# A change to a kernel

A Trainium2 kernel in raw Bass. Each change is traced through the code before it is run; then its result is given, and at the end why.

## The inputs

From the reference program:

~~~python
kernel_name = 'mk_cond_resid_d2_seqx_r2_2d6c65'
~~~

The reference program's inputs, by name, type and shape:

~~~text
x: float32 [16, 512, 512]
cond_1024: float32 [16, 512]
L0_cond_base_up: float32 [512, 512]
L0_cond_base_down: float32 [512, 512]
L0_cond_ln_gamma: float32 [512]
L0_cond_ln_beta: float32 [512]
L0_cond_W1: float32 [512, 512]
L0_cond_bias1: float32 [512]
L0_cond_W2: float32 [512, 16384]
L0_cond_bias2: float32 [16384]
L1_cond_Wx: float32 [512, 512]
L1_cond_Wh: float32 [512, 512]
L1_cond_b: float32 [512]
~~~

## The kernel

This version passes the check below. Parts that the changes do not touch are left out, as marked.

~~~python
from contextlib import ExitStack
import concourse.bass as bass
from concourse import mybir
P = 128
F32 = mybir.dt.float32
F32R = mybir.dt.float32r
F16 = mybir.dt.float16
U32 = mybir.dt.uint32
ALU = mybir.AluOpType
ACT = mybir.ActivationFunctionType
AX = mybir.AxisListType
RANK = 8
LN_EPS = 1e-5
PARTS = 2
H_SCALE = 2.0 ** 15
W_TOP = 2.0 ** 14
W_LEAST = 2.0 ** -26
GROUPS = 2
REPS = 2
HI, LO = 0, 1
PASSES = ((HI, HI), (HI, LO), (LO, HI))
BULK_BANKS = 6
IDLE_MM = 3
BANK_U = 0
BANK_MID = (1, 2, 3, 1)
BANK_V = 0
# ... lines 27 to 40 stand in the diff
        first, end = i, total * sum(shares[:n + 1]) / sum(shares)
        while i < len(costs) and at + costs[i] / 2 <= end:
            at += costs[i]
            i += 1
        out.append((first, i if n < len(shares) - 1 else len(costs)))
    return out
def first_items(kt):
    items = [(m, k, p) for m in range(kt - 1) for k in range(kt) for p in range(len(PASSES))]
# ... lines 49 to 60 stand in the diff
    if rank:
        items = main[0] + main[1] + low[0] + main[2][:6] + low[1] + main[2][6:] + low[2] + main[3] + low[3]
        return items
    else:
        items = main[0][:9] + main[1][:9] + main[0][9:] + main[1][9:]
    for m in range(2, kt):
        items += main[m]
    return items
# ... lines 69 to 73 left out
U_SLOT = (-2, -2, -2, -1)
V_SLOT = (10, 10, 10, 11)
MID_SLOTS = (-1, (0.6,) + (1,) * 10)
OUT_SLOTS = (11, (0.6,) + (1,) * 10)
# ... lines 78 to 88 stand in the diff
    TC = 512 // B
    NC = T // TC
    HT = KT // 2
    COLS = B * TC
    GB = B // GROUPS
    GC = GB * TC
    QUARTER = D * RANK
    W2C = P * RANK
    HALVES = 2 * 4 * KT
    HK = KT // 2
    WCOLS = W2C // COLG
    assert COLS == 512 and GB * RANK * REPS == P and NC % 2 == 0 and KT == 4 and TC == 32
    with ExitStack() as ctx:
        def sb(name, shape, dt=F32):
            return ctx.enter_context(nc.sbuf_tensor(name, shape, dt))
# ... lines 104 to 107 left out
        down_s = sb("down_s", [P, 2, KT, D], F32R)
        up_s = sb("up_s", [P, 2, KT, D], F32R)
        wx_s = sb("wx_s", [P, 2, KT, D], F32R)
        wh_s = sb("wh_s", [P, PARTS, KT, D], F16)
        a2_s = sb("a2_s", [P, KT, GROUPS, P], F32R)
        b1_s = sb("b1_s", [P, KT, GROUPS, P], F32R)
        b2_s = sb("b2_s", [P, 2, GROUPS, D], F32R)
        a1_s = sb("a1_s", [P, 2, GROUPS, D], F32R)
        RING = 4
        work = sb("work", [P, RING + 2, KT * 512])
        xw = work[:, 2:4, :].rearrange("p s (k n) -> p s k n", k=KT)
        xn = work[:, 4, :].rearrange("p (b k q) -> p b k q", b=B, k=KT)
# ... lines 120 to 126 stand in the diff
        gel = sb("gel", [P, 2, COLS])
        both = sb("both", [P // 2, COLS])
        rank = sb("rank", [P // 2, COLS])
        rank_s = sb("rank_s", [P, COLS], F32R)
        mask = sb("mask", [P // 2, COLS], U32)
        mask_b = sb("mask_b", [P, 2, GB])
        mask_i = sb("mask_i", [P, GB], U32)
        ident = sb("ident", [P, P])
# ... lines 135 to 139 left out
        z0s = sb("z0s", [P, KT, B])
        wmax = sb("wmax", [P, 3])
        top = sb("top", [1, 2])
        exp_bits = sb("exp_bits", [1, 1])
        top_i = sb("top_i", [1, 1], U32)
        sc1 = sb("sc1", [1, 3])
        ones = sb("ones", [1, P])
# ... lines 147 to 153 stand in the diff
        ln = sb("ln", [B, 8])
        cT = sb("cT", [P, KT, B])
        h_rep = sb("h_rep", [P, KT, GROUPS, REPS, GB])
        vT = sb("vT", [P, 4, KT])
        bias2T = sb("bias2T", [P, 4, KT, RANK])
        fac = sb("fac", [P, 2, GROUPS, REPS, GB, RANK])
        rec = psum("rec", [P, 2, 512])
        R = [rec[:, f, 0:HT * (PARTS + 1) * B].rearrange("p (m j b) -> p m j b", m=HT, j=PARTS + 1) for f in range(2)]
        bulk = psum("bulk", [P, BULK_BANKS, 512])
        Z0 = rec[:, 1, 0:KT * B].rearrange("p (k b) -> p k b", k=KT)
# ... lines 164 to 169 left out
        ring_in = [sem(f"ring_in{i}") for i in range(RING)]
        wh_in = sem("wh_in")
        x_in = [sem(f"x_in{k}") for k in range(KT)]
        y_out = sem("y_out")
        pool_set = sem("pool_set")
# ... lines 175 to 178 left out
        h0_mm = sem("h0_mm")
# ... lines 180 to 182 left out
        hT_mm = sem("hT_mm")
        hT_done = sem("hT_done")
        z0_done = sem("z0_done")
        up_tr = sem("up_tr")
        up_split = sem("up_split")
        w_hi = sem("w_hi")
        w_split = sem("w_split")
        wmax_done = sem("wmax_done")
        wmax_tr = sem("wmax_tr")
        sc1_done = sem("sc1_done")
        scl_mm = sem("scl_mm")
        scl_done = sem("scl_done")
        wh_hi = sem("wh_hi")
        wh_split = sem("wh_split")
        fac_hi = sem("fac_hi")
        up_hi = sem("up_hi")
        row_mm = sem("row_mm")
# ... lines 200 to 208 left out
        out_mm = sem("out_mm")
        xw_mm = sem("xw_mm")
# ... lines 211 to 215 left out
        rank_sum = sem("rank_sum")
# ... lines 217 to 221 left out
        x1_done = sem("x1_done")
        x1hi_done = sem("x1hi_done")
        x1lo_done = sem("x1lo_done")
        xw_done = sem("xw_done")
# ... lines 226 to 229 left out
        xw_placed = sem("xw_placed")
        sum_done = sem("sum_done")
        w2_v = w2.rearrange("(k p) n -> p k n", p=P)
# ... lines 233 to 239 stand in the diff
            e = W2_ENTRY + i
# ... lines 241 to 246 stand in the diff
            q, dt = W2_TILES[n]
            if q in (1, 2):
                return (fac[:, n % 2, :, 0].rearrange("p g b r -> p g (b r)"),
                        (b1_s if q == 1 else a2_s)[:, dt].rearrange("p g (s n) -> p s g n", s=2))
            return (turned(n).rearrange("p (g n) -> p g n", g=GROUPS),
                    (a1_s if q == 0 else b2_s)[:, :, :, dt * P:(dt + 1) * P])
        def need(eng, s, n):
            if not isinstance(n, int) or n > 0:
                eng.wait_ge(s, n)
# ... lines 256 to 261 left out
        def stage_plan(items, by_slot):
            ends = {max(i for i, it in enumerate(items) if it[0] == m): m for m in range(KT)}
            starts = {min(i for i, it in enumerate(items) if it[0] == m): m for m in range(KT)}
            at = {m: next(r for r, part in by_slot.items() if i in part) for i, m in ends.items()}
            return items, by_slot, starts, ends, at
        def plan(rank, first, shares):
            items = dense_items(KT, rank)
# ... lines 269 to 284 left out
        STEADY = {"u": U_SLOT, "v": V_SLOT, "mid": plan(True, *MID_SLOTS), "out": plan(True, *OUT_SLOTS),
                  "xw": plan(False, *XW_SLOTS)}
        STEADY = follow(STEADY, X1LO_SLOT)
        def at_slots(items, slots, sizes):
            by_slot, a = {}, 0
            for r, size in zip(slots, sizes):
                by_slot[r] = range(by_slot[r].start if r in by_slot else a, a + size)
# ... lines 292 to 306 stand in the diff
            return [m for m in range(KT) if at[m] == t]
        def run_chunks(dense_slot, chunk, ahead):
            for r in ahead:
                dense_slot(1, r)
# ... lines 311 to 313 left out
        def _(sp):
            sp.dma_start(cn[:, 0, :], cond).then_inc(cond_in, 16)
            sp.dma_start(w1_f, w1.rearrange("(k p) n -> p k n", p=P)).then_inc(w1_in, 16)
            def load(e):
                if e - RING == UP_ENTRY:
                    sp.wait_ge(up_tr, KT)
                elif e - RING == DOWN_ENTRY:
                    sp.wait_ge(w_split, 1)
                elif e - RING == WX_ENTRY:
                    sp.wait_ge(w_split, 2)
                elif e - RING >= W2_ENTRY:
                    f = e - RING - W2_ENTRY
                    sp.wait_ge(row_mm, f + 1 if e - RING < WX_ENTRY else f)
                if e in (UP_ENTRY, DOWN_ENTRY, WX_ENTRY):
                    w = {UP_ENTRY: up, DOWN_ENTRY: down, WX_ENTRY: wx}[e]
                    src, kt = w.rearrange("(k p) n -> p k n", p=P), KT
                else:
                    i = e - W2_ENTRY - (e > WX_ENTRY)
                    q, dt = W2_TILES[i // 2]
                    c0 = q * QUARTER + dt * W2C
                    src, kt = w2_v[:, i % 2 * HK:(i % 2 + 1) * HK, c0:c0 + W2C], HK
                sp.dma_start(work[:, e % RING, :].rearrange("p (k n) -> p k n", k=kt),
                             src).then_inc(ring_in[e % RING], 16)
# ... lines 337 to 350 stand in the diff
                    load_x(c, k)
            def store_y(c, quarters):
                for k in range(KT):
                    sp.wait_ge(y_done, c * KT + k + 1)
                    for i in quarters:
                        move_y(sp, c, k, i)
# ... lines 357 to 363 left out
            sp.wait_ge(y_out, IN_OUT * NC)
        @block.gpsimd
        def _(pool):
            nc.gpsimd.memset(ident[:], 0.0).then_inc(pool_set, 1)
            nc.gpsimd.memset(mask_b[:], 1.0).then_inc(pool_set, 1)
            pool.wait_ge(pool_set, 2)
            nc.gpsimd.affine_select(out=ident[:], in_=ident[:], compare_op=ALU.not_equal, fill=1.0, base=0,
                                    pattern=[[-1, P]], channel_multiplier=1).then_inc(pool_set, 1)
            for rep in range(REPS):
                m = mask_b[:, rep, :]
                base = -rep * GB * RANK
                nc.gpsimd.affine_select(out=m, in_=m, compare_op=ALU.is_ge, fill=0.0, base=base,
                                        pattern=[[-RANK, GB]], channel_multiplier=1).then_inc(pool_set, 1)
                pool.wait_ge(pool_set, 4 + 2 * rep)
                nc.gpsimd.affine_select(out=m, in_=m, compare_op=ALU.is_ge, fill=0.0, base=RANK - 1 - base,
                                        pattern=[[RANK, GB]], channel_multiplier=-1).then_inc(pool_set, 1)
            for c in range(NC):
                pool.wait_ge(x1lo_done, (c + 1) * KT)
                for t in range(TC):
                    pool.wait_ge(h_done, 2 * (c * TC + t) + 2)
                    xs = x1[c % 3].rearrange("p k (b t) -> p k b t", t=TC)[:, :, :, t]
                    nc.gpsimd.tensor_tensor(xs, xs, hf[:, t % 4], ALU.add).then_inc(sum_done, 1)
        @block.scalar
        def _(act):
            for v, vec in enumerate((gamma, beta, bias1, b)):
                act.dma_start(vecs[v * KT:(v + 1) * KT, :], vec.rearrange("(k p) -> k p", p=P)).then_inc(vec_in, 16)
            act.wait_ge(ln_chain, 5)
            nc.scalar.activation(ln[:, 4:5], ln[:, 3:4], ACT.Sqrt).then_inc(sqrt_done, 1)
            nc.scalar.activation(seen[0:B], ln[:, 3:4], ACT.Gelu)
# ... lines 393 to 400 stand in the diff
                for r in range(REPS):
                    last = nc.scalar.activation(h_rep[:, m, :, r, :], bulk[:, BANK_W1, m * B:(m + 1) * B].rearrange(
                        "p (g b) -> p g b", g=GROUPS), ACT.Gelu, bias=vT[:, 2, m:m + 1])
# ... lines 404 to 411 stand in the diff
                src, dst = factor_views(n)
                if W2_TILES[n][0] in (0, 3):
                    act.wait_ge(fac_tr, turned_count(n))
                nc.scalar.copy(dst[:, HI], src).then_inc(fac_hi, 1)
            def row_copy(n):
# ... lines 417 to 419 left out
                nc.scalar.copy(wrow[:, n % 2, :], bulk[:, BANK_ROW + n % 2, 0:WCOLS]).then_inc(row_done, 1)
            def place(n, f):
                c, t = n // TC, n % TC
                if t == 0:
                    act.wait_ge(xw_done, (c + 1) * KT)
# ... lines 425 to 427 left out
            def dense_slot(n, r):
                at = sched(n)
                for k in tile_at(at["xhi"], r):
                    act.wait_ge(x_tr, n * KT + k + 1)
                    if k == 0:
                        need(act, mid_mm, n * KT)
                    nc.scalar.copy(act_x[:, HI, k], x1[n % 3][:, k]).then_inc(xhi_done, 1)
                for e, slot, mm, bank in ((0, at["ub"], u_mm, BANK_U), (1, at["vb"], v_mm, BANK_V)):
                    if r == slot:
                        act.wait_ge(mm, n + 1)
                        need(act, rank_sel, 2 * n + e)
                        nc.scalar.copy(both[:], bulk[P // 2:P, bank, :]).then_inc(rank_low, 1)
                for m in tile_at(at["gel"], r):
                    act.wait_ge(mid_mm, n * KT + m + 1)
                    need(act, mid_done, n * KT + m - 1)
                    if m == 0:
                        need(act, out_mm, n * KT)
                    nc.scalar.activation(gel[:, m % 2], bulk[:, BANK_MID[m], :], ACT.Gelu)
                    nc.scalar.activation(mid_s[:, HI, m], bulk[:, BANK_MID[m], :], ACT.Gelu).then_inc(gel_done, 1)
                for m in tile_at(at["x1hi"], r):
                    act.wait_ge(x1_done, n * KT + m + 1)
                    if m == 0:
# ... lines 450 to 468 stand in the diff
                if i == WX_HI_AT:
# ... lines 470 to 476 stand in the diff
                    n = c * TC + t
                    for f in range(2):
                        half = slice(f * HT, (f + 1) * HT)
# ... lines 480 to 495 left out
        def _(dve):
            links = {chain: 0, ln_chain: 0}
            def link(ins, s=chain):
                links[s] += 1
                ins.then_inc(s, 1)
                dve.wait_ge(s, links[s])
# ... lines 502 to 520 left out
            link(nc.vector.tensor_scalar(cn[:, 1, :], cn[:, 1, :], ln[:, 6:7], None, ALU.mult), ln_chain)
            dve.wait_ge(vec_tr, 1)
            nc.vector.tensor_copy(vT[:], bulk[:, BANK_COND, 256:256 + 4 * KT].rearrange("p (v k) -> p v k", v=4)).then_inc(vT_done, 1)
            dve.wait_ge(cond_tr, 1)
            dve.wait_ge(vT_done, 1)
            for k in range(KT):
                last = nc.vector.tensor_scalar(cT[:, k, :], bulk[:, BANK_COND, k * B:(k + 1) * B], vT[:, 0, k:k + 1],
                                               vT[:, 1, k:k + 1], ALU.mult, ALU.add)
            last.then_inc(cT_done, 1)
# ... lines 530 to 569 stand in the diff
                dve.wait_ge(fac_mm, n + 1)
                if n == 0:
                    dve.wait_ge(small_in, 64)
                if n >= 2:
                    dve.wait_ge(fac_split, n - 1)
                sums = rec[:, n % 2, 0:RANK * REPS * B]
                bias = bias2T[:, q, dt:dt + 1, :]
                if q in (1, 2):
                    out = f[:, :, 0]
                    sums = sums.rearrange("p (r g e b) -> p g e b r", r=RANK, g=GROUPS, e=REPS)[:, :, 0]
                    bias = bias.rearrange("p (o a) r -> p o a r", o=1).broadcast_to([P, GROUPS, GB, RANK])
                else:
                    out = f.rearrange("p g e b r -> p (g e b) r")
                    sums = sums.rearrange("p (r c) -> p c r", r=RANK)
                    bias = bias.broadcast_to([P, REPS * B, RANK])
                nc.vector.tensor_tensor(out, sums, bias, ALU.add).then_inc(fac_done, 1)
            def split_factor(n):
                src, dst = factor_views(n)
# ... lines 588 to 595 stand in the diff
                at = sched(n)
                for k in tile_at(at["xt"], r):
                    turn_x(n, k)
                for k in tile_at(at["xlo"], r):
                    dve.wait_ge(xhi_done, n * KT + k + 1)
                    nc.vector.tensor_tensor(act_x[:, LO, k], x1[n % 3][:, k], act_x[:, HI, k].bitcast(F32),
                                            ALU.subtract).then_inc(xlo_done, 1)
                for e, name, bank in ((0, "u", BANK_U), (1, "v", BANK_V)):
                    if r == at[name + "a"]:
                        dve.wait_ge(rank_low, 2 * n + e + 1)
                        nc.vector.tensor_tensor(both[:], both[:], bulk[0:P // 2, bank, :], ALU.add).then_inc(rank_sum, 1)
                    if r == at[name + "sel"]:
                        dve.wait_ge(rank_sum, 2 * n + e + 1)
                        nc.vector.copy_predicated(rank[:], mask[:], both[:]).then_inc(rank_sel, 1)
                        dve.wait_ge(rank_sel, 2 * n + e + 1)
                        if e == 0:
                            need(dve, out_mm, n * KT)
                        else:
                            dve.wait_ge(mid_mm, (n + 1) * KT)
                        nc.vector.tensor_copy(rank_s[0:P // 2, :], rank[:]).then_inc(rank_rnd, 1)
                    if r == at[name + "lo"]:
                        dve.wait_ge(rank_rnd, 2 * n + e + 1)
                        nc.vector.tensor_tensor(rank_s[P // 2:P, :], rank[:], rank_s[0:P // 2, :].bitcast(F32),
                                                ALU.subtract).then_inc(rank_done, 1)
                for m in tile_at(at["mlo"], r):
                    dve.wait_ge(gel_done, n * KT + m + 1)
                    nc.vector.tensor_tensor(mid_s[:, LO, m], gel[:, m % 2], mid_s[:, HI, m].bitcast(F32),
                                            ALU.subtract).then_inc(mid_done, 1)
# ... lines 624 to 641 stand in the diff
                        factor(n)
                for n in range(LAST + 1):
                    if i == 2 * n + (3 if W2_TILES[n][0] in (1, 2) else 4):
                        split_factor(n)
                if i == WH_LO_AT:
                    dve.wait_ge(wh_hi, 1)
                    nc.vector.scalar_tensor_tensor(out=wh_s[:, 1], in0=wh_f, scalar=w_scale, in1=wh_s[:, 0],
                                                   op0=ALU.mult, op1=ALU.subtract).then_inc(wh_split, 1)
# ... lines 650 to 656 stand in the diff
                    n = c * TC + t
                    for f in range(2):
                        half = slice(f * HT, (f + 1) * HT)
                        if n == 0:
                            dve.wait_ge(xw_done, KT)
                            nc.vector.tensor_tensor(z[:, half], z0s[:, half], xw[:, 0].rearrange(
                                "p k (b t) -> p k b t", t=TC)[:, half, :, 0], ALU.add).then_inc(z_done, 1)
                            continue
                        dve.wait_ge(rec_mm, 2 * (n - 1) + f + 1)
                        nc.vector.tensor_reduce(z[:, half], R[f].rearrange("p m j b -> p m b j"),
                                                AX.X, ALU.add).then_inc(z_done, 1)
                    for f in range(2):
                        half = slice(f * HT, (f + 1) * HT)
                        dve.wait_ge(tanh_done, 2 * n + f + 1)
                        nc.vector.tensor_scalar(hs[:, half, 0, :], hf[:, t % 4, half], H_SCALE, None,
                                                ALU.mult).then_inc(hi_done, 1)
# ... lines 673 to 676 left out
                    for k in tile_at(Y_SLOT, t) if c >= 1 else ():
                        turn_y(c - 1, k)
                    if c + 1 < NC:
                        dense_slot(c + 1, t)
                    if c + 2 < NC:
                        dense_slot(c + 2, t - TC)
            run_chunks(dense_slot, chunk, ())
            for k in range(KT):
                turn_y(NC - 1, k)
# ... lines 686 to 698 stand in the diff
                                ident[0:4 * KT, 0:4 * KT]).then_inc(vec_tr, 1)
            def first_state(m):
                for k in range(KT):
                    last = nc.tensor.matmul(Z0[:, m, :], wh_f[:, k, m * P:(m + 1) * P], h0T[:, k, :],
                                            start=(k == 0), stop=(k == KT - 1))
                return last
            pe.wait_ge(ln_chain, 10)
            pe.wait_ge(vT_done, 1)
            for k in range(KT):
# ... lines 708 to 713 stand in the diff
                for k in range(KT):
                    last = nc.tensor.matmul(bulk[:, BANK_W1, m * B:(m + 1) * B], w1_f[:, k, m * P:(m + 1) * P], cT[:, k, :],
                                            start=(k == 0), stop=(k == KT - 1))
# ... lines 717 to 727 stand in the diff
                for g in range(GROUPS):
                    last = nc.tensor.transpose(turned(n)[:, g * P:(g + 1) * P],
                                               fac[:, n % 2, g].rearrange("p e b r -> p (e b r)"), ident[:])
# ... lines 731 to 736 stand in the diff
                    pe.wait_ge(fac_split, n - 1)
                wv = wrow[:, n % 2, :].rearrange("p (d s) -> p d s", s=RANK // COLG)
                for r in range(RANK // COLG):
                    last = nc.tensor.transpose(rec[:, n % 2, r * P:(r + 1) * P], wv[:, :, r], ident[:])
                last.then_inc(fac_mm, 1)
            def row(i):
                n, half = i // 2, i % 2
                if i == 0:
                    pe.wait_ge(hT_done, 1)
                if n >= 2 and half == 0:
                    pe.wait_ge(row_done, n - 1)
                arrived(pe, w2_entry(i))
                raw = work[:, w2_entry(i) % RING, :].rearrange("p (k m j) -> p k m j", k=HK, j=COLG)
                for k in range(HK):
                    for j in range(COLG):
                        last = nc.tensor.matmul(bulk[j * SQ:(j + 1) * SQ, BANK_ROW + n % 2, 0:WCOLS],
                                                h_rep[:, half * HK + k].rearrange("p g e b -> p (g e b)"), raw[:, k, :, j],
                                                start=(half == k == 0), stop=(half == 1 and k == HK - 1),
                                                skip_group_check=True)
                last.then_inc(row_mm, 1)
            def rank_in(out_bank, fac_s, src, k):
                for g in range(GROUPS):
                    for a in (HI, LO):
                        last = nc.tensor.matmul(bulk[:, out_bank, g * GC:(g + 1) * GC], fac_s[:, k, g, :],
# ... lines 761 to 763 left out
            def dense(stage_plan, i, banks, w_s, src, rank_f, done):
                items, _, starts, ends, _ = stage_plan
                m, k, p = items[i]
                if p >= 0:
                    a, w = PASSES[p]
                    mm = nc.tensor.matmul(bulk[:, banks[m], :], w_s[:, w, k, m * P:(m + 1) * P], src[:, a, k, :],
                                          start=(i in starts), stop=(i in ends), skip_group_check=True)
                else:
                    mm = nc.tensor.matmul(bulk[:, banks[m], k * GC:(k + 1) * GC],
                                          rank_f[:, -1 - p, k, m * P:(m + 1) * P], rank_s[:, k * GC:(k + 1) * GC],
                                          start=False, stop=(i in ends), skip_group_check=True)
                if i in ends:
                    mm.then_inc(done, 1)
            def quadrant(fo, fi):
                for m in range(HT):
                    for k in range(fi * HT, (fi + 1) * HT):
                        n = fo * HT + m
                        for q in range(PARTS):
                            last = nc.tensor.matmul(R[fo][:, m, 0:PARTS, :], wh_s[:, q, k, n * P:(n + 1) * P],
# ... lines 783 to 785 left out
            def dense_slot(n, r):
                mid, out, xw_plan = sched(n)["mid"], sched(n)["out"], sched(n)["xw"]
                for k in tile_at(sched(n)["u"], r):
# ... lines 789 to 791 left out
                    last = rank_in(BANK_U, a2_s, act_x, k)
                    if k == KT - 1:
                        last.then_inc(u_mm, 1)
                for i in mid[1].get(r, ()):
                    m, k, p = mid[0][i]
# ... lines 797 to 804 stand in the diff
                        pe.wait_ge(xlo_done, k + 1)
                    if p == -1 and m == k == 0:
# ... lines 807 to 809 left out
                    dense(mid, i, BANK_MID, down_s, act_x, b2_s, mid_mm)
                for k in tile_at(sched(n)["v"], r):
# ... lines 812 to 814 left out
                    last = rank_in(BANK_V, b1_s, mid_s, k)
                    if k == KT - 1:
                        last.then_inc(v_mm, 1)
                for i in out[1].get(r, ()):
# ... lines 819 to 831 stand in the diff
                        pe.wait_ge(w_split, 2)
# ... lines 833 to 855 stand in the diff
                    last.then_inc(h0_mm, 1)
                if i == SCALE_AT:
                    pe.wait_ge(sc1_done, 1)
                    nc.tensor.matmul(bulk[:, BANK_SCALE, 0:3], ones[:], sc1[:], start=True, stop=True).then_inc(scl_mm, 1)
                dense_slot(0, i)
            def chunk(c):
                if c == 0:
                    pe.wait_ge(wh_split, 1)
                for t in range(TC):
# ... lines 865 to 899 left out
~~~

## The check

Each version is built for the chip and then run in the instruction-level simulator with its race detector on. The run must end, and the outputs must be finite and agree with the reference within bounds. A version can fail by a data race, a semaphore race, a deadlock, NaN or inf, wrong values, a read of memory that it has not written, or a refusal by the build. The simulator fills memory that was never written with NaN and refuses most reads of bytes that still belong to an earlier tile. The race detector takes semaphore waits and drains, with what follows from them, as order. Queue order serves between TensorE's matmuls and transposes, except in the row-tile case below; on another engine it does not order a compute instruction's write after an earlier compute instruction's read, whatever the distance. It also counts as data races, when nothing orders them, two engines on one PSUM bank and 32-partition quadrant, reads included; two matmuls from different row tiles of one tiling mode into one bank and quadrant; and two Pool instructions in which different Q7 cores both read or both write the same 16 partitions, the cores being counted from each operand's start partition. A wait on an engine's compute instruction covers its earlier compute instructions. Most reads of SBUF or PSUM bytes last written under another tensor's name are refused, padding included.

## Change 1, to the kernel above

~~~diff
--- before.py
+++ after.py
@@ -27,14 +27,16 @@
 BANK_OUT = (2, 3, 1, 2)
 BANK_XW = (4, 5, 1, 3)
 BANK_ROW = 4
-BANK_UP = (3, 2, 1, 3)
+FIRST_OUT = (2, 3, 1, 0)
+FIRST_XW = (4, 5, 2, 3)
+BANK_UP = (3, 2, 1)
 BANK_COND = 5
 BANK_W1 = 4
 BANK_SCALE = 0
 COLG = 4
 BANK_IDLE = 0
 SQ = 32
-WARM_MM = 12
+WARM_MM = (12, 16, 8)
 def portions(costs, shares):
     total, out, i, at = sum(costs), [], 0, 0.0
     for n in range(len(shares)):
@@ -49,12 +51,16 @@
     items += [(m, g, -1 - w) for m in range(kt - 1) for g in range(GROUPS) for w in (HI, LO)]
     items += [(kt - 1, k, p) for k in range(kt) for p in range(len(PASSES))]
     return items + [(kt - 1, g, -1 - w) for g in range(GROUPS) for w in (HI, LO)]
+def first_out_items(kt):
+    main = [[(m, k, p) for k in range(kt) for p in range(len(PASSES))] for m in range(kt)]
+    low = [[(m, g, -1 - w) for g in range(GROUPS) for w in (HI, LO)] for m in range(kt)]
+    return main[0] + main[1] + main[2] + low[0] + main[3][:6] + low[1] + main[3][6:] + low[2] + low[3]
 def first_xw_items(kt):
     def part(pair, k):
         return [(m, k, p) for m in pair for p in range(len(PASSES))]
-    early, late = (0, 1), (2, 3)
-    items = [it for pair in (early, late) for k in range(kt - 1) for it in part(pair, k)]
-    return items + part(early, kt - 1) + part(late, kt - 1)
+    early, late = (2, 3), (0, 1)
+    order = [(early, 0), (early, 1), (late, 0), (late, 1), (early, 2), (late, 2), (late, 3), (early, 3)]
+    return [it for pair, k in order for it in part(pair, k)]
 def dense_items(kt, rank):
     main = [[(m, k, p) for k in range(kt) for p in range(len(PASSES))] for m in range(kt)]
     low = [[(m, g, -1 - w) for g in range(GROUPS) for w in (HI, LO)] for m in range(kt)]
@@ -78,11 +84,10 @@
 XW_SLOTS = (22, (1,) * 8)
 Y_SLOT = (3, 4, 7, 9)
 STREAM = 40
-UP3_AT, STATE_AT, SCALE_AT = 1, 1, 2
-WH_HI_AT, WH_LO_AT = 2, 3
-WX_HI_AT, WX_LO_AT = 28, 29
-NEXT_ACT = {35: range(-21, -9), 39: range(-9, 0)}
-NEXT_DVE = {35: range(-21, -9), 39: range(-9, 0)}
+STATE_AT, WMAX_AT, SCALE_AT = 0, 1, 2
+WH_HI_AT, WH_LO_AT = 4, 12
+WX_HI_AT, WX_LO_AT = 30, 31
+NEXT_AT = {38: range(-21, -9), 39: range(-9, 0)}
 def build(nc: bass.Bass, x, cond, down, up, gamma, beta, w1, bias1, w2, bias2, wx, wh, b, y):
     B, T, D = x.shape
     KT = D // P
@@ -120,7 +125,7 @@
         yn = work[:, 2:4, :].rearrange("p s (b k q) -> p s b k q", b=B, k=KT)
         x1 = [work[:, s, :].rearrange("p (k n) -> p k n", k=KT) for s in (5, 0, 1)]
         up_f, down_f, wx_f = [work[:, s, :].rearrange("p (k n) -> p k n", k=KT) for s in range(3)]
-        wh_f = work[:, RING + 1, :].rearrange("p (k n) -> p k n", k=KT)
+        wh_f = sb("wh_f", [P, KT, D])[:]
         act_x = sb("act_x", [P, 2, KT, COLS], F32R)
         act_s = sb("act_s", [P, 2, KT, COLS], F32R)
         mid_s = sb("mid_s", [P, 2, KT, COLS], F32R)
@@ -147,7 +152,7 @@
         scl = sb("scl", [P, 3])
         w_scale, fwd, inv = scl[:, 0:1], scl[:, 1:2], scl[:, 2:3]
         bs = sb("bs", [P, KT])
-        w1_f = work[:, RING, :].rearrange("p (k n) -> p k n", k=KT)
+        w1_f = work[:, RING + 1, :].rearrange("p (k n) -> p k n", k=KT)
         wrow = sb("wrow", [P, 2, WCOLS])
         cn = gel[0:B]
         vecs = hf[0:4 * KT].rearrange("p s k b -> p (s k b)")[:, 0:P]
@@ -233,7 +238,7 @@
         W2_TILES = [(q, dt) for q in (2, 3, 1, 0) for dt in range(KT)]
         LAST = len(W2_TILES) - 1
         UP_ENTRY, DOWN_ENTRY, W2_ENTRY = 0, 1, 2
-        WX_ENTRY = HALVES + 2 - 4
+        WX_ENTRY = HALVES + 2 - 3
         def arrived(eng, e):
             eng.wait_ge(ring_in[e % RING], 16 * (e // RING + 1))
         def w2_entry(i):
@@ -241,6 +246,8 @@
             return e if e < WX_ENTRY else e + 1
         def turned(n):
             return rec[:, n % 2, 512 - GROUPS * P:512]
+        def up_bank(k):
+            return bulk[:, BANK_UP[k], :] if k < len(BANK_UP) else rec[:, 0, :]
         def turned_count(n):
             return (n % 8) - 3 if n < 8 else (n - 12) + 5
         def factor_views(n):
@@ -292,15 +299,16 @@
                 a += size
             assert a == len(items)
             return stage_plan(items, by_slot)
-        FIRST = {"u": (10,) * KT, "v": (25,) * KT,
-                 "mid": at_slots(first_items(KT), (7, 8, 9, 11, 13, 14, 17, 19, 21), (6, 6, 6, 6, 6, 6, 12, 12, 4)),
-                 "out": at_slots(first_items(KT), (23, 24, 26, 26, 27, 28, 30, 32, 33, 34, 36),
-                                 (6, 6, 6, 6, 6, 6, 4, 4, 4, 12, 4)),
-                 "xw": at_slots(first_xw_items(KT), (33, 35, 37, 37, 38, 38, 39, 39), (6,) * 8),
-                 "xt": (5, 5, 6, 6), "xhi": (5, 6, 6, 7), "xlo": (6, 6, 7, 7),
-                 "ub": 11, "ua": 12, "usel": 13, "ulo": 14, "gel": (17, 18, 19, 22), "mlo": (18, 19, 20, 22),
-                 "vb": 25, "va": 26, "vsel": 27, "vlo": 28, "x1": (31, 33, 34, 37), "x1hi": (32, 33, 34, 37),
-                 "x1lo": (32, 34, 35, 38), "xwev": (40,) * KT}
+        STEADY["out_banks"], STEADY["xw_banks"] = BANK_OUT, BANK_XW
+        FIRST = {"u": (9,) * KT, "v": (25,) * KT,
+                 "mid": at_slots(first_items(KT), (4, 5, 5, 7, 13, 15, 18, 19, 21), (6, 6, 6, 6, 6, 6, 12, 12, 4)),
+                 "out": at_slots(first_out_items(KT), (23, 24, 26, 27, 28, 29, 30, 30, 31, 32, 33, 35),
+                                 (6, 6, 6, 6, 6, 6, 4, 6, 4, 6, 4, 4)),
+                 "xw": at_slots(first_xw_items(KT), (33, 34, 35, 35, 36, 36, 38, 38), (6,) * 8),
+                 "xt": (-1, -1, -1, -1), "xhi": (-1, -1, -1, -1), "xlo": (-1, -1, -1, 1),
+                 "ub": 9, "ua": 10, "usel": 11, "ulo": 13, "gel": (18, 18, 19, 22), "mlo": (18, 19, 20, 22),
+                 "vb": 26, "va": 27, "vsel": 28, "vlo": 29, "x1": (31, 32, 34, 36), "x1hi": (31, 32, 34, 36),
+                 "x1lo": (32, 33, 35, 37), "xwev": (40,) * KT, "out_banks": FIRST_OUT, "xw_banks": FIRST_XW}
         def sched(n):
             return STEADY if n else FIRST
         def tile_at(at, t):
@@ -337,14 +345,13 @@
             def load_x(c, k):
                 for i in range(P // SQ):
                     sp.dma_start(xn[i * SQ:(i + 1) * SQ, :, k, :], rows(x, c, k)[i]).then_inc(x_in[k], 16)
-            for e in range(HALVES + 3):
+            load(UP_ENTRY)
+            for k in range(KT):
+                load_x(0, k)
+            load(DOWN_ENTRY)
+            sp.dma_start(wh_f, wh.rearrange("(k p) n -> p k n", p=P)).then_inc(wh_in, 16)
+            for e in range(W2_ENTRY, HALVES + 3):
                 load(e)
-                if e == DOWN_ENTRY:
-                    sp.dma_start(wh_f, wh.rearrange("(k p) n -> p k n", p=P)).then_inc(wh_in, 16)
-                if e == RING - 1:
-                    sp.wait_ge(hT_mm, 1)
-                    for k in range(KT):
-                        load_x(0, k)
             def next_x(c):
                 for k in range(KT):
                     sp.wait_ge(x_tr, (c - 1) * KT + k + 1)
@@ -393,8 +400,6 @@
             for q in range(4):
                 act.dma_start(bias2T[:, q], bias2[q * QUARTER:(q + 1) * QUARTER].rearrange(
                     "(k p r) -> p k r", p=P, r=RANK)).then_inc(small_in, 16)
-            arrived(act, DOWN_ENTRY)
-            nc.scalar.copy(down_s[:, HI], down_f).then_inc(w_hi, 1)
             act.wait_ge(hT_mm, 1)
             act.wait_ge(vT_done, 1)
             for m in range(KT):
@@ -404,8 +409,8 @@
             last.then_inc(hT_done, 1)
             def up_high(k):
                 act.wait_ge(up_tr, k + 1)
-                nc.scalar.copy(up_s[:, HI, k], bulk[:, BANK_UP[k], :]).then_inc(up_hi, 1)
-            for k in range(KT - 1):
+                nc.scalar.copy(up_s[:, HI, k], up_bank(k)).then_inc(up_hi, 1)
+            for k in range(KT):
                 up_high(k)
             def factor_high(n):
                 act.wait_ge(fac_done, n + 1)
@@ -450,19 +455,22 @@
                         need(act, xw_mm, n * KT)
                     nc.scalar.copy(act_s[:, HI, m], x1[n % 3][:, m]).then_inc(x1hi_done, 1)
                 for m in tile_at(at["xwev"], r):
+                    if n == 0 and m % 2:
+                        continue
                     act.wait_ge(xw_mm, n * KT + m + 1)
                     if m == 0:
                         need(act, y_out, IN_OUT * (n - 1))
-                    nc.scalar.activation(xw[:, n % 2, m], bulk[:, BANK_XW[m], :], ACT.Identity,
+                    nc.scalar.activation(xw[:, n % 2, m], bulk[:, at["xw_banks"][m], :], ACT.Identity,
                                          bias=bs[:, m:m + 1], scale=fwd).then_inc(xw_done, 1)
+            dense_slot(0, -1)
+            arrived(act, DOWN_ENTRY)
+            nc.scalar.copy(down_s[:, HI], down_f).then_inc(w_hi, 1)
             for i in range(STREAM + 1):
                 if i % 2 and i < HALVES:
                     row_copy(i // 2)
                 for n in range(LAST + 1):
                     if i == 2 * n + 3:
                         factor_high(n)
-                if i == UP3_AT:
-                    up_high(KT - 1)
                 if i == WH_HI_AT:
                     act.wait_ge(scl_done, 1)
                     nc.scalar.activation(wh_s[:, 0], wh_f, ACT.Identity, scale=w_scale).then_inc(wh_hi, 1)
@@ -470,7 +478,7 @@
                     arrived(act, WX_ENTRY)
                     nc.scalar.copy(wx_s[:, HI], wx_f).then_inc(w_hi, 1)
                 dense_slot(0, i)
-                for r in NEXT_ACT.get(i, ()):
+                for r in NEXT_AT.get(i, ()):
                     dense_slot(1, r)
             def chunk(c):
                 for t in range(TC):
@@ -530,40 +538,13 @@
             def split_weight(n, src, dst):
                 dve.wait_ge(w_hi, n + 1)
                 nc.vector.tensor_tensor(dst[:, LO], src, dst[:, HI].bitcast(F32), ALU.subtract).then_inc(w_split, 1)
-            split_weight(0, down_f, down_s)
-            dve.wait_ge(wh_in, 16)
-            w_rows = wh_f.rearrange("p k n -> p (k n)")
-            link(nc.vector.tensor_reduce(wmax[:, 0:1], w_rows, AX.X, ALU.max))
-            link(nc.vector.tensor_reduce(wmax[:, 1:2], w_rows, AX.X, ALU.min))
-            nc.vector.scalar_tensor_tensor(out=wmax[:, 2:3], in0=wmax[:, 1:2], scalar=-1.0, in1=wmax[:, 0:1],
-                                           op0=ALU.mult, op1=ALU.max).then_inc(wmax_done, 1)
             def split_up(k):
-                src = bulk[:, BANK_UP[k], :]
+                src = up_bank(k)
                 dve.wait_ge(up_hi, k + 1)
                 nc.vector.tensor_tensor(up_s[:, LO, k], src, up_s[:, HI, k].bitcast(F32),
                                         ALU.subtract).then_inc(up_split, 1)
-            for k in range(KT - 1):
+            for k in range(KT):
                 split_up(k)
-            dve.wait_ge(wmax_tr, 1)
-            link(nc.vector.tensor_reduce(top[:, 0:1], bulk[0:1, BANK_SCALE, 0:P], AX.X, ALU.max))
-            link(nc.vector.tensor_scalar(top[:, 1:2], top[:, 0:1], W_LEAST, None, ALU.max))
-            link(nc.vector.tensor_tensor(top_i[:], top[:, 1:2].bitcast(U32), exp_bits[:].bitcast(U32),
-                                         ALU.bitwise_and))
-            link(nc.vector.tensor_scalar(sc1[:, 2:3], top_i[:].bitcast(F32), 1 / (W_TOP * H_SCALE), None, ALU.mult))
-            link(nc.vector.reciprocal(sc1[:, 1:2], sc1[:, 2:3]))
-            nc.vector.tensor_scalar(sc1[:, 0:1], sc1[:, 1:2], 1 / H_SCALE, None, ALU.mult).then_inc(sc1_done, 1)
-            dve.wait_ge(pool_set, 7)
-            link(nc.vector.tensor_tensor(mask_i[:], mask_b[:, 0, :], mask_b[:, 1, :], ALU.add))
-            mv = mask[:].rearrange("p (g b t) -> p g b t", g=GROUPS, t=TC)
-            for g in range(GROUPS):
-                nc.vector.tensor_copy(mv[:, g], mask_i[0:P // 2, :].rearrange("p (b o) -> p b o", o=1)
-                                      .broadcast_to([P // 2, GB, TC]))
-            dve.wait_ge(scl_mm, 1)
-            link(nc.vector.tensor_copy(scl[:], bulk[:, BANK_SCALE, 0:3]))
-            nc.vector.tensor_scalar(bs[:], vT[:, 3, :], fwd, None, ALU.mult).then_inc(scl_done, 1)
-            dve.wait_ge(h0_mm, 1)
-            nc.vector.tensor_scalar(z0s[:], Z0, fwd, None, ALU.mult).then_inc(z0_done, 1)
-            split_up(KT - 1)
             def factor(n):
                 q, dt = W2_TILES[n]
                 f = fac[:, n % 2]
@@ -588,8 +569,8 @@
                 dve.wait_ge(fac_hi, n + 1)
                 nc.vector.tensor_tensor(dst[:, LO], src, dst[:, HI].bitcast(F32), ALU.subtract).then_inc(fac_split, 1)
             def turn_x(n, k):
-                if n == 0:
-                    dve.wait_ge(wh_split, 1)
+                if n == 0 and k == 0:
+                    dve.wait_ge(hT_mm, 1)
                 dve.wait_ge(x_in[k], IN_OUT // KT * (n + 1))
                 nc.vector.transpose(x1[n % 3][:, k].rearrange("p (b t) -> p b t", t=TC), xn[:, :, k, :]).then_inc(x_tr, 1)
             def dense_slot(n, r):
@@ -624,18 +605,50 @@
                 for m in tile_at(at["x1"], r):
                     dve.wait_ge(out_mm, n * KT + m + 1)
                     nc.vector.scalar_tensor_tensor(out=x1[n % 3][:, m], in0=x1[n % 3][:, m], scalar=2.0,
-                                                   in1=bulk[:, BANK_OUT[m], :], op0=ALU.mult,
+                                                   in1=bulk[:, at["out_banks"][m], :], op0=ALU.mult,
                                                    op1=ALU.add).then_inc(x1_done, 1)
                 for m in tile_at(at["x1lo"], r):
                     dve.wait_ge(x1hi_done, n * KT + m + 1)
                     nc.vector.tensor_tensor(act_s[:, LO, m], x1[n % 3][:, m], act_s[:, HI, m].bitcast(F32),
                                             ALU.subtract).then_inc(x1lo_done, 1)
+                for m in tile_at(at["xwev"], r) if n == 0 else ():
+                    if m % 2:
+                        dve.wait_ge(xw_mm, m + 1)
+                        nc.vector.tensor_scalar(xw[:, 0, m], bulk[:, at["xw_banks"][m], :], fwd, bs[:, m:m + 1],
+                                                ALU.mult, ALU.add).then_inc(xw_done, 1)
             def turn_y(c, k):
                 if k == 0:
                     dve.wait_ge(sum_done, TC * (c + 1))
                     dve.wait_ge(xw_placed, 2 * (TC * (c + 1) - 1))
                 nc.vector.transpose(yn[:, c % 2, :, k, :], x1[c % 3][:, k].rearrange(
                     "p (b t) -> p b t", t=TC)).then_inc(y_done, 1)
+            dense_slot(0, -1)
+            split_weight(0, down_f, down_s)
+            dve.wait_ge(wh_in, 16)
+            w_rows = wh_f.rearrange("p k n -> p (k n)")
+            link(nc.vector.tensor_reduce(wmax[:, 0:1], w_rows, AX.X, ALU.max))
+            link(nc.vector.tensor_reduce(wmax[:, 1:2], w_rows, AX.X, ALU.min))
+            nc.vector.scalar_tensor_tensor(out=wmax[:, 2:3], in0=wmax[:, 1:2], scalar=-1.0, in1=wmax[:, 0:1],
+                                           op0=ALU.mult, op1=ALU.max).then_inc(wmax_done, 1)
+            dve.wait_ge(wmax_tr, 1)
+            link(nc.vector.tensor_reduce(top[:, 0:1], bulk[0:1, BANK_SCALE, 0:P], AX.X, ALU.max))
+            link(nc.vector.tensor_scalar(top[:, 1:2], top[:, 0:1], W_LEAST, None, ALU.max))
+            link(nc.vector.tensor_tensor(top_i[:], top[:, 1:2].bitcast(U32), exp_bits[:].bitcast(U32),
+                                         ALU.bitwise_and))
+            link(nc.vector.tensor_scalar(sc1[:, 2:3], top_i[:].bitcast(F32), 1 / (W_TOP * H_SCALE), None, ALU.mult))
+            link(nc.vector.reciprocal(sc1[:, 1:2], sc1[:, 2:3]))
+            nc.vector.tensor_scalar(sc1[:, 0:1], sc1[:, 1:2], 1 / H_SCALE, None, ALU.mult).then_inc(sc1_done, 1)
+            dve.wait_ge(pool_set, 7)
+            link(nc.vector.tensor_tensor(mask_i[:], mask_b[:, 0, :], mask_b[:, 1, :], ALU.add))
+            mv = mask[:].rearrange("p (g b t) -> p g b t", g=GROUPS, t=TC)
+            for g in range(GROUPS):
+                nc.vector.tensor_copy(mv[:, g], mask_i[0:P // 2, :].rearrange("p (b o) -> p b o", o=1)
+                                      .broadcast_to([P // 2, GB, TC]))
+            dve.wait_ge(scl_mm, 1)
+            link(nc.vector.tensor_copy(scl[:], bulk[:, BANK_SCALE, 0:3]))
+            nc.vector.tensor_scalar(bs[:], vT[:, 3, :], fwd, None, ALU.mult).then_inc(scl_done, 1)
+            dve.wait_ge(h0_mm, 1)
+            nc.vector.tensor_scalar(z0s[:], Z0, fwd, None, ALU.mult).then_inc(z0_done, 1)
             for i in range(STREAM + 1):
                 for n in range(LAST + 1):
                     if i == 2 * n + 3:
@@ -650,7 +663,7 @@
                 if i == WX_LO_AT:
                     split_weight(1, wx_f, wx_s)
                 dense_slot(0, i)
-                for r in NEXT_DVE.get(i, ()):
+                for r in NEXT_AT.get(i, ()):
                     dense_slot(1, r)
             def chunk(c):
                 for t in range(TC):
@@ -686,13 +699,16 @@
         @block.tensor
         def _(pe):
             pe.wait_ge(pool_set, 3)
-            for _ in range(WARM_MM):
-                nc.tensor.transpose(bulk[:, 5, 0:P], ident[:], ident[:])
+            def keep_warm(count):
+                for _ in range(count):
+                    nc.tensor.transpose(bulk[:, BANK_IDLE, 0:P], ident[:], ident[:])
+            keep_warm(WARM_MM[0])
             pe.wait_ge(cond_in, 16)
             for k in range(KT):
                 last = nc.tensor.transpose(bulk[:, BANK_COND, (KT + k) * B:(KT + k + 1) * B],
                                            cn[:, 0, k * P:(k + 1) * P], ident[0:B, 0:B])
             last.then_inc(h0_tr, 1)
+            keep_warm(WARM_MM[1])
             pe.wait_ge(vec_in, 64)
             pe.wait_ge(h0T_done, 1)
             nc.tensor.transpose(bulk[:, BANK_COND, 256:256 + 4 * KT], vecs,
@@ -708,6 +724,7 @@
                 last = nc.tensor.transpose(bulk[:, BANK_COND, k * B:(k + 1) * B], cn[:, 1, k * P:(k + 1) * P],
                                            ident[0:B, 0:B])
             last.then_inc(cond_tr, 1)
+            keep_warm(WARM_MM[2])
             pe.wait_ge(cT_done, 1)
             pe.wait_ge(w1_in, 16)
             for m in range(KT):
@@ -717,11 +734,11 @@
             last.then_inc(hT_mm, 1)
             def turn_up(k):
                 for n in range(KT):
-                    last = nc.tensor.transpose(bulk[:, BANK_UP[k], n * P:(n + 1) * P],
+                    last = nc.tensor.transpose(up_bank(k)[:, n * P:(n + 1) * P],
                                                up_f[:, n, k * P:(k + 1) * P], ident[:])
                 last.then_inc(up_tr, 1)
             arrived(pe, UP_ENTRY)
-            for k in range(KT - 1):
+            for k in range(KT):
                 turn_up(k)
             def turn(n):
                 pe.wait_ge(fac_done, n + 1)
@@ -731,6 +748,8 @@
                 last.then_inc(fac_tr, 1)
             def spread(n):
                 pe.wait_ge(row_done, n + 1)
+                if n == 0:
+                    pe.wait_ge(up_split, KT)
                 if n == 1:
                     pe.wait_ge(z0_done, 1)
                 if n >= 2:
@@ -797,8 +816,10 @@
                     if i == 0 and n == 0:
                         pe.wait_ge(w_split, 1)
                         pe.wait_ge(up_split, KT)
-                    if i in mid[2] and m in (0, 2):
-                        need(pe, xw_done, (n - 1) * KT + 3 + m // 2)
+                    if n == 1 and i in mid[2] and m == 1:
+                        pe.wait_ge(xw_done, KT)
+                    if n > 1 and i in mid[2] and m in (0, 2):
+                        pe.wait_ge(xw_done, (n - 1) * KT + 3 + m // 2)
                     if i in mid[2] and m == KT - 1:
                         pe.wait_ge(gel_done, n * KT + 1)
                     if n == 0 and m == 0 and p == 0:
@@ -819,13 +840,15 @@
                     m, k, p = out[0][i]
                     if i == 0:
                         pe.wait_ge(mid_done, n * KT + KT)
-                    if i in out[2] and m == KT - 1:
+                    if n == 0 and i in out[2] and m == KT - 1:
+                        pe.wait_ge(rank_sum, 2)
+                    if n and i in out[2] and m == KT - 1:
                         pe.wait_ge(x1_done, n * KT + 1)
                     if p == -1 and m == k == 0:
                         pe.wait_ge(rank_done, 2 * n + 2)
                     if n == 0 and p == -1 and k == 0:
                         pe.wait_ge(fac_split, 3 * KT + m + 1)
-                    dense(out, i, BANK_OUT, up_s, mid_s, a1_s, out_mm)
+                    dense(out, i, sched(n)["out_banks"], up_s, mid_s, a1_s, out_mm)
                 for i in xw_plan[1].get(r, ()):
                     m, k, p = xw_plan[0][i]
                     if i == 0 and n == 0:
@@ -833,23 +856,24 @@
                     if i in xw_plan[2] and m < 2:
                         need(pe, xw_done, (n - 1) * KT + m + 1)
                     if n == 0 and i in xw_plan[2] and m == 2:
-                        pe.wait_ge(x1_done, m + 1)
-                    if p == 0 and m == 0:
+                        pe.wait_ge(x1_done, 2)
+                    if p == 0 and m == (0 if n else 2):
                         pe.wait_ge(x1lo_done, n * KT + k + 1)
-                    dense(xw_plan, i, BANK_XW, wx_s, act_s, None, xw_mm)
+                    if n == 0 and k == KT - 1 and p == 0 and m == 0:
+                        pe.wait_ge(x1lo_done, KT)
+                    dense(xw_plan, i, sched(n)["xw_banks"], wx_s, act_s, None, xw_mm)
             for i in range(STREAM + 1):
-                if i < HALVES:
+                if i % 2 and i < HALVES:
+                    row(i - 1)
                     row(i)
                 if i % 2 == 0 and 0 <= i // 2 - 1 <= LAST:
                     spread(i // 2 - 1)
                 if i % 2 and 0 <= i // 2 - 1 <= LAST and W2_TILES[i // 2 - 1][0] in (0, 3):
                     turn(i // 2 - 1)
-                if i == UP3_AT:
-                    pe.wait_ge(up_split, 1)
-                    turn_up(KT - 1)
-                if i == STATE_AT:
+                if i == WMAX_AT:
                     pe.wait_ge(wmax_done, 1)
                     nc.tensor.transpose(bulk[0:1, BANK_SCALE, 0:P], wmax[:, 2:3], ident[:]).then_inc(wmax_tr, 1)
+                if i == STATE_AT:
                     pe.wait_ge(wh_in, 16)
                     for m in range(KT):
                         last = first_state(m)
~~~

### Trace

Step 1. Hunks in order.
- Constants: FIRST_OUT and FIRST_XW are added, BANK_UP is cut to three banks, and WARM_MM becomes a tuple.
- New `first_out_items` and a new order in `first_xw_items`.
- *_AT values move, and NEXT_AT replaces NEXT_ACT and NEXT_DVE.
- `wh_f` becomes its own SBUF tensor, and `w1_f` moves from work slot 4 to slot 5.
- `WX_ENTRY = HALVES + 2 - 3`.
- `up_bank(k)` puts k=3 in rec bank 0.
- FIRST schedule: x turning moves to slot -1; out and xw banks are per schedule.
- SP: x loads move ahead of DOWN and wh.
- ACT: the down_s copy moves after `dense_slot(0, -1)`, all four up_high run early, and odd xwev tiles are skipped for n=0.
- DVE: the preamble moves below turn_y, four split_up run early, and odd xwev tiles are evacuated here.
- PE: keep_warm in bank 0, turn_up for four k, two rows per odd i, new waits in spread, mid, out and xw.

Step 2. Early x loads. `xn` is work slot 4, and `w1_f` no longer lives there. `turn_x(0, 0)` writes `x1[0]`, which is slot 5 and now holds `w1_f`. Does a W1 matmul still read it? `dve.wait_ge(hT_mm, 1)` sits on the last W1 matmul and covers the earlier ones. Closed; both names are views of `work`.

Step 3. Fourth up tile in rec bank 0. PE writes it and signals up_tr=4. ACT copies it (up_hi=4), then DVE subtracts (up_split=4). The next writer of rec bank 0 is `spread(0)`, which has `pe.wait_ge(up_split, KT)`. Z0 is in rec bank 1, and `spread(1)` waits z0_done. No conflict remains there.

Step 4. Start-up for deadlock. SP issues UP, the x loads, DOWN, wh and entries 2 and 3 with no wait; entry 4 waits up_tr 4, entry 5 waits w_split 1, entry 6 waits row_mm 1. DVE runs split_up 0..3, then turn_x 0..3; ACT makes xhi, and DVE follows with xlo 0..2. ACT then copies down_s, so w_hi=1, w_split=1 and wmax_done follow. PE at i=0 runs first_state; at i=1 it runs row(0) and row(1) from entries 2 and 3, then the wmax transpose. sc1_done precedes i=2, where scl_mm is issued. DVE then gives scl_done and z0_done, and spread(1) at i=4 proceeds. There is no cycle in this chain.

Step 5. keep_warm in bank 0. The three bursts precede any other printed use of bank 0 (SCALE at i=1, U at 9), while DVE reads condition data from bank 5. Disjoint banks.

Step 6. FIRST banks. xw m=2,3 use banks 2 and 3, where out m=0,1 were; `pe.wait_ge(x1_done, 2)` covers both reads. out m=3 uses bank 0 after `rank_sum, 2`, which follows both halves' reads of U and V. xw m=0,1 in banks 4 and 5 start at slot 35, after spread(15) at i=32 has waited row_done 16. xw_done now has two incrementing engines; in chunk 1, mid waits for the full KT=4 first, so a later wait for 1 or 2 is already met. These hold.

Step 7. The ring entry of wx. KT=4, so HALVES = 2*4*4 = 32. Before, WX_ENTRY = 30 and 30 % 4 = 2. After, WX_ENTRY = 31 and 31 % 4 = 3. `load(31)` writes `work[:, e % RING, :]`, which is slot 3, and increments ring_in[3]. The reader's view is the unchanged context line `up_f, down_f, wx_f = [work[:, s, :]... for s in range(3)]`, so `wx_f` is slot 2. Could another line retarget it? The reads are `nc.scalar.copy(wx_s[:, HI], wx_f)` and `split_weight(1, wx_f, wx_s)`, both by that name, and no printed line redefines it. The view and the load therefore disagree.

Step 8. What occupies slot 2 at that time? `w2_entry(28)` = 30, in slot 2. w2_entry(29), (30) and (31) are 32, 33 and 34, in slots 0, 1 and 2. `range(W2_ENTRY, HALVES + 3)` ends at 34. For load(34), e - RING = 30 < 31 and f = 28, so SP waits row_mm 29, then the DMA writes slot 2 with row 31's half tile and increments ring_in[2] to 144.

ACT at i=30 runs `arrived(act, WX_ENTRY)`, meaning ring_in[3] >= 16*8 = 128, then reads slot 2. That wait says nothing about `ring_in[2]` reaching 144.

Step 9. Does anything else order the DMA of entry 34 with that ACT read? The DMA's only gate is row_mm 29, from a PE matmul at i=29; nothing in it waits for ACT's copy or for w_split 2 (that branch needs e = 35, never loaded). In the other direction, the DMA's completion is seen only by row(31) on PE at i=31. ACT's work up to i=30 depends on rows through 29: row_copy(14) is its last, and row_copy(15) stands at i=31, after the WX copy. The FIRST slots ACT has run by then (gel to 22, vb at 26) depend on nothing after row 31. So write and read of slot 2 are unordered. DVE's split at i=31 waits only w_hi 2, which ACT's copy supplies, and the same holds there.

Completion on ring_in[3] cannot stand in: the Trainium skill's DMA page says nothing orders DMAs across the 16 engines and that the ordering available is the completion semaphore of the DMA concerned.

Step 10. Even on a schedule without overlap, wx_s would hold w2 values and xw would be wrong. That is a second consequence, which shows only at the output comparison; the bytes are written w2 data, so no unwritten read arises.

Step 11. Weighing. Start-up, banks and the other moved buffers close by the lines named. The shifted WX_ENTRY leaves wx_f on slot 2 while DMA entry 34 writes that slot with no order against the ACT and DVE reads. The detector should report this at stream step 30 or 31, before wrong outputs can be compared. The forecast is a data race, with wrong values as the runner-up.

Verdict before the run: it fails with a data race (chance of passing: 3 in 100).

### Result

The version failed with a data race.

~~~text
RaceCondition: Single-core race (core 0)
READ(work) without proper synchronization with prior op WRITE(work) that updates ring_in2 to 144, but this READ only waited on ring_in2 >= 128. The prior op is SDMA packets on HWDGE queue of SP (qSPDynamicHW) engines 0,1,2,3,4,5,6,7,8,9,10,11,12,13,14,15 (#53 on engine 0).
Prior Instruction I-136 :  SP DMACopy wait:S[row_mm]>=29 out=[dt.float32@work_set+4096:[[12288, 128], [1024, 2], [1, 1024]]] in=[dt.float32@in_L0_cond_W2_dram_set+4197376:[[16384, 128], [2097152, 2], [1, 1024]]] queue=qSPDynamicHW mode=Copy oob_is_err=True cce_op=AluOpType.bypass single_packet=False ant_dge_precooked=True  update:S[ring_in2]+=16
Current Instruction I-1944 : ACT TensorCopy wait:S[ring_in3]>=128 out=[dt.float32r@wx_s_set:[[4096, 128], [1, 2048]]] in=[dt.float32@work_set+4096:[[12288, 128], [1, 2048]]]  update:S[w_hi]++1
~~~

## Trying a fix

Steps 7 to 9 found this. `I-136` is the DMA of entry 34 into slot 2, raising `ring_in2` to 144; `I-1944` is the copy of `wx_f`, waiting for entry 31 with `ring_in3>=128`. The view must name slot 3; `up_f` and `down_f` already match their entries.

~~~diff
--- before.py
+++ after.py
@@ -125,5 +125,5 @@
         yn = work[:, 2:4, :].rearrange("p s (b k q) -> p s b k q", b=B, k=KT)
         x1 = [work[:, s, :].rearrange("p (k n) -> p k n", k=KT) for s in (5, 0, 1)]
-        up_f, down_f, wx_f = [work[:, s, :].rearrange("p (k n) -> p k n", k=KT) for s in range(3)]
+        up_f, down_f, wx_f = [work[:, s, :].rearrange("p (k n) -> p k n", k=KT) for s in (0, 1, 3)]
         wh_f = sb("wh_f", [P, KT, D])[:]
         act_x = sb("act_x", [P, 2, KT, COLS], F32R)
~~~

Entry 31 is the eighth load of slot 3, so `ring_in3>=128` covers the data, and entry 35 is never loaded. The load waits for `row_mm` 26, after entry 27 was read. The later owner `xw[:, 1]` is written after `xw_mm`, which follows `w_split` 2. No space is added. The remaining risk is a second fault after stream step 30, in the new banks or the evacuation shared by two engines. Chance of passing: 86 in 100.

The patched version passed the check.

The run confirms that reading slot 3 removes the reported race and that no second fault stood behind it in the simulator; the patched version was not run on a chip. The patch cures the fault by moving the view, adds no wait and keeps the whole change, the later `WX_ENTRY` included. The branch `elif e - RING == WX_ENTRY` in `load` never fires with the later `WX_ENTRY`; with the view on slot 3 this is harmless, since no later entry takes slot 3. No other place needs mending.

## Why change 1 failed

A fixed view of a ring slot must name the slot that its entry loads, because the wait in `arrived` vouches for that entry's load and not for a later load into another slot. The rule follows from the ring's modulo, and the Trainium skill's DMA page agrees that the ordering available is the DMA's own completion semaphore.

Before the change, entry 30 landed in slot 2, the slot that `wx_f` viewed. The copy waited on that slot's semaphore, and `load(34)` waited for `w_split` 2, so the slot was not refilled until both readers had finished.

A chip would be harmed: by the code, whichever access comes first, `wx_s` receives w2 data in place of wx (not run).

The trace in hindsight. The forecast of a data race was right, and the cause is the one reported. Steps 7 to 9 decided it, and their numbers recount and match the message. The DVE read in step 9 is not named by the message. Step 10's second consequence, w2 values in `wx_s`, follows from the code but was not seen, since the run stopped at the race; in the patched version `wx_f` is the slot that entry 31 loads. The closings of start-up and banks in steps 2 to 6 agree with the patched version, which keeps those lines and passed.

To carry over. When a ring entry index moves, recompute its slot modulo the ring size and compare it with every fixed view of that slot; then check that any load which reuses the viewed slot is still ordered after the view's readers.
